# Two-layer transformer with cross-attention, expert-routed self-attention and mixture-of-experts feed-forward

A Trainium2 kernel in raw Bass, and a series of changes to it. Each change is traced through the code, then its result is given.

The kernel handles the batch in groups of four, and each engine runs its own `Fori` loop over the `NG` groups. The sync engine loads inputs and stores the output, the tensor engine does matmuls and transposes into PSUM, ScalarE does exponentials, GELU and copies out of PSUM, and the vector engine and GPSIMD do masks, sums, softmax maxima, routing and norms. Activations pass through SBUF buffers `X[0]` to `X[4]`, and the PSUM tensors `psS`, `psO`, `psX` and `psY` are used again in every phase. All order between engines comes from semaphores that only count upward: `at(g, name, n)` turns a count within a group into a threshold by adding `g * per[name]`, where `per` holds the increments each semaphore receives per group.

## The inputs

The reference program's inputs, by name, type and shape:

~~~text
x: float32 [64, 128, 128]
ctx_1024: float32 [64, 120, 128]
mask_Bx1xSxS2_if1: int32 [64, 1, 128, 120]
L0_xattn_Wk: float32 [128, 128]
L0_xattn_Wv: float32 [128, 128]
L0_xattn_bv: float32 [128]
L0_xattn_Wq: float32 [128, 128]
L0_xattn_bq: float32 [128]
L0_xattn_Wo: float32 [128, 128]
L0_xattn_bo: float32 [128]
L0_ffn_Wq: float32 [4, 128, 128]
L0_ffn_bq: float32 [4, 128]
L0_ffn_Wk: float32 [4, 128, 128]
L0_ffn_bk: float32 [4, 128]
L0_ffn_Wv: float32 [4, 128, 128]
L0_ffn_bv: float32 [4, 128]
L0_ffn_Wg1: float32 [128, 128]
L0_ffn_bg1: float32 [128]
L0_ffn_Wg2: float32 [128, 4]
L0_ffn_bg2: float32 [4]
L0_ffn_Wo: float32 [128, 128]
L0_ffn_bo: float32 [128]
L1_xattn_Wq: float32 [128, 128]
L1_xattn_bq: float32 [128]
L1_xattn_Wk: float32 [128, 128]
L1_xattn_bk: float32 [128]
L1_xattn_Wv: float32 [128, 128]
L1_xattn_bv: float32 [128]
L1_xattn_Wo: float32 [128, 128]
L1_xattn_bo: float32 [128]
L1_ffn_router_w: float32 [8, 128]
L1_ffn_w1: float32 [8, 256, 128]
L1_ffn_b1: float32 [8, 256]
L1_ffn_w2: float32 [8, 128, 256]
L1_ffn_b2: float32 [8, 128]
~~~

## The kernel

This version passes the check below. Parts that the changes do not touch are left out, as marked.

~~~python
from contextlib import ExitStack
import numpy as np
import concourse.bass as bass
from concourse import mybir
ALU = mybir.AluOpType
ACT = mybir.ActivationFunctionType
AX_X = mybir.AxisListType.X
F32 = mybir.dt.float32
BF16 = mybir.dt.bfloat16
I32 = mybir.dt.int32
P = 128
GROUP = 4
HEADS = 16
DH = P // HEADS
HALF = HEADS // 2
VW = 32
EPS = 1e-5
BIG = 1e30
MASKED = -60000.0
HUGE = 3e38
UNITS = 2 * GROUP
PARTS = (0, 64, 96)
def build(nc, d):
    B, TOK, C = d["x"].shape
    KEYS = d["ctx"].shape[1]
    E0 = d["ffn_bg2"].shape[1]
    E1, HID = d["moe_b1"].shape[1] , d["moe_b1"].shape[2] * P
    FC = HID // P
    NG = B // GROUP
    ctx = ExitStack()
    per = {}
    def sb(name, shape, dt=F32):
        return ctx.enter_context(nc.sbuf_tensor(name, shape, dt))
    def sem(name, per_group=0):
        s = ctx.enter_context(nc.semaphore(name))
        per[name] = per_group
        due[name] = s
        return s
    due = {}
    def at(g, name, n):
        return g * per[name] + n
    with ctx:
        ident = sb("ident", [P, P])
        identb = sb("identb", [P, P], BF16)
        sel = sb("sel", [P, HEADS, P], BF16)
        hmask = sb("hmask", [P, HEADS])
        tri = sb("tri", [P, E1, E1])
        xa_w = sb("xa_w", [P, 4, P])
        xa_b = sb("xa_b", [P, 3])
        bvrep = sb("bvrep", [P, P])
# ... lines 51 to 70 left out
        X = [sb(f"X{i}", [P, GROUP, P]) for i in range(5)]
        XB = [sb(f"XB{i}", [P, GROUP, P]) for i in range(3)]
        ctx_in = sb("ctx_in", [P, GROUP, P])
        msk_in = sb("msk_in", [P, GROUP, KEYS], I32)
        CT = sb("CT", [P, GROUP, P])
# ... lines 76 to 87 left out
        XT = sb("XT", [P, GROUP, P])
# ... lines 89 to 135 left out
        psS = [ctx.enter_context(nc.psum_tensor(f"psS{i}", [P, 2, 512], F32)) for i in range(2)]
        psO = [ctx.enter_context(nc.psum_tensor(f"psO{i}", [P, 512], F32)) for i in range(2)]
        psX = ctx.enter_context(nc.psum_tensor("psX", [P, 512], F32))
        psY = ctx.enter_context(nc.psum_tensor("psY", [P, 512], F32))
        def four(t):
            return t[:, :].rearrange("p (b c) -> p b c", b=GROUP)
# ... lines 142 to 198 left out
        mp_s = sem("mp_s", 2 * 4)
        st_p = sem("st_p", 2 * UNITS)
        pr_s = sem("pr_s", 2 * UNITS)
        pv_p = sem("pv_p", 2 * UNITS)
        oa_s = sem("oa_s", 2 * GROUP)
        ew_v = sem("ew_v", 1)
        ew_s = sem("ew_s", 1)
        to_p = sem("to_p", 2 * GROUP)
        os_s = sem("os_s", 2 * GROUP)
        or_s = sem("or_s", 2 * GROUP)
        at_s = sem("at_s", 2 * GROUP)
        at_p = sem("at_p", 2 * GROUP)
        atT_s = sem("atT_s", 2 * GROUP)
        out_p = sem("out_p", 2 * GROUP)
        cr_s = sem("cr_s", 2)
        cr_p = sem("cr_p", 1)
        c32_s = sem("c32_s", 1)
        cp_s = sem("cp_s", 4)
        h_p = sem("h_p", E1 * FC)
        cb_p = sem("cb_p", E1)
        h_s = sem("h_s", E1 * FC)
        hs_s = sem("hs_s", E1 * FC)
        y_p = sem("y_p", E1 * FC)
        block = ctx.enter_context(nc.Block())
        LOADS = [(ident, "ident"), (identb, "identb"), (sel, "sel"), (hmask, "hmask"), (tri, "tri"),
                 (xa_w, "xa_w"), (xa_b, "xa_b"), (bvrep, "bvrep"), (brow, "brow"), (ff_w, "ff_w"),
                 (ff_b, "ff_b"), (ff_g1, "ff_g1"), (ff_bg1, "ff_bg1"), (ff_g2, "ff_g2"),
                 (ff_bg2, "ff_bg2"), (ff_wo, "ff_wo"), (xb_w, "xb_w"), (xb_b, "xb_b"), (mo_r, "mo_r"),
                 (mo_w1, "mo_w1"), (mo_b1, "mo_b1"), (mo_w2, "mo_w2")]
        BROADCAST = {"bvrep": P, "ff_bg2": E0, "brow": 3 * P, "tri": E1 * E1}
        ALL_CONSTS = 16 * (len(LOADS) + 1)
        FILLS = 6
        @block.sync
        def _(sp):
            for tile, name in LOADS:
                src = d[name]
                if name in ("ff_bg2", "brow"):
                    sp.dma_start(tile[:], src.partition_broadcast(P)).then_inc(consts, 16)
                else:
                    sp.dma_start(tile[:], src).then_inc(consts, 16)
            sp.wait_ge(fills, FILLS)
            sp.dma_start(mo_b2[0:E1, :], d["mo_b2"]).then_inc(consts, 16)
            with sp.Fori(0, NG) as g:
                first = sp.snap(g * GROUP)
                x_before = sp.snap(g * per["x_new"])
                mask_before = sp.snap(g * per["mzs"])
                x_after = sp.snap(g * per["x_new"] + per["x_new"])
                sp.wait_ge(x_new, x_before)
                sp.dma_start(X[0][:], d["x"][bass.ds(first, GROUP), :, :]
                             .rearrange("b t c -> t b c")).then_inc(x_in, 16)
                sp.wait_ge(ctp, g)
                sp.dma_start(ctx_in[0:KEYS, :, :], d["ctx"][bass.ds(first, GROUP), :, :]
                             .rearrange("b t c -> t b c")).then_inc(c_in, 16)
                sp.wait_ge(mzs, mask_before)
                sp.dma_start(msk_in[:], d["mask"][bass.ds(first, GROUP), :, :]
                             .rearrange("b t k -> t b k")).then_inc(m_in, 16)
                sp.wait_ge(x_new, x_after)
                sp.dma_start(d["out"][bass.ds(first, GROUP), :, :].rearrange("b t c -> t b c"),
                             X[4][:]).then_inc(x_out, 16)
            sp.wait_ge(x_out, 16 * NG)
        @block.gpsimd
        def _(gp):
            nc.gpsimd.memset(mo_b2[:], 0.0).then_inc(fills, 1)
            nc.gpsimd.memset(vz[:], 0.0).then_inc(fills, 1)
            nc.gpsimd.memset(mr[:], 0.0).then_inc(fills, 1)
            nc.gpsimd.memset(powm[:], -0.5).then_inc(fills, 1)
            nc.gpsimd.memset(epst[:], EPS).then_inc(fills, 1)
            gp.wait_ge(fills, 5)
            vpair = vz[:].rearrange("p b (m u) w -> p (b m) u w", u=2)
            nc.gpsimd.memset(vpair[:, :, 0, DH:DH + 1], 1.0)
            nc.gpsimd.memset(vpair[:, :, 1, 16 + DH:16 + DH + 1], 1.0).then_inc(fills, 1)
            gp.wait_ge(consts, ALL_CONSTS)
            with gp.Fori(0, NG) as g:
                def rstd_of(layer):
                    gp.wait_ge(ln_s, at(g, "ln_s", 2 * layer + 2))
                    nc.gpsimd.tensor_tensor(ve[:], mv[:, :, 1], epst[:], ALU.add).then_inc(ln_v, 1)
                    gp.wait_ge(ln_v, at(g, "ln_v", layer + 1))
                    nc.gpsimd.tensor_tensor(rstd[:], ve[:], powm[:], ALU.pow).then_inc(ln_r, 1)
                def add_bias(i):
                    bias = bo_a[:] if i == 0 else brow[:, i, :]
                    nc.gpsimd.tensor_tensor(XB[i][:], X[i][:],
                                            bias.rearrange("p (o c) -> p o c", o=1).broadcast_to([P, GROUP, P]),
                                            ALU.add).then_inc(xbs, 1)
                def mask_heads(which):
                    for b in range(2, GROUP):
                        if which == 0:
                            gp.wait_ge(q_s, at(g, "q_s", b + 1))
                        else:
                            gp.wait_ge(q_s, at(g, "q_s", GROUP + 1))
                        nc.gpsimd.tensor_tensor(
                            qm[:, b, :, :],
                            qt[:, b, :].rearrange("p (o t) -> p o t", o=1).broadcast_to([P, HEADS, P]),
                            hmask[:].rearrange("p (h o) -> p h o", o=1).broadcast_to([P, HEADS, P]),
                            ALU.mult).then_inc(qm_g, 1)
                gp.wait_ge(x_in, at(g, "x_in", 16))
                rstd_of(0)
                gp.wait_ge(fold_s, 2)
                add_bias(0)
                rstd_of(1)
                add_bias(1)
                mask_heads(0)
                rstd_of(2)
                add_bias(2)
                mask_heads(1)
                rstd_of(3)
        @block.scalar
        def _(act):
            act.wait_ge(consts, ALL_CONSTS)
            act.wait_ge(fills, FILLS)
            act.wait_ge(fold_p, 2)
            nc.scalar.activation(wvo[:], psX[:, 0:P], ACT.Copy).then_inc(fold_s, 1)
            with act.Fori(0, NG) as g:
                def xt_copy(layer):
                    act.wait_ge(xtp, at(g, "xtp", layer + 1))
                    nc.scalar.activation(XT[:], four(psY), ACT.Copy).then_inc(xts, 1)
                def top_exp(which, n):
                    act.wait_ge(tk, at(g, "tk", 11 * which + 7))
                    nc.scalar.activation(le[:, :, 0:n], ld[:, :, 0:n], ACT.Exp).then_inc(le_s, 1)
                def heads(which, nk):
                    for n in range(UNITS + 3):
                        if n < UNITS:
                            act.wait_ge(st_p, at(g, "st_p", which * UNITS + n + 1))
                            if n >= 2:
                                act.wait_ge(pv_p, at(g, "pv_p", which * UNITS + n - 1))
                            nc.scalar.activation(pr[n % 2][0:nk], psS[n % 2][0:nk].rearrange(
                                "p a (h t) -> p (a h) t", t=P), ACT.Exp).then_inc(pr_s, 1)
                        if n % 2 == 0 and n >= 2:
                            b = n // 2 - 1
                            if b < GROUP:
                                act.wait_ge(pv_p, at(g, "pv_p", which * UNITS + 2 * b + 2))
                                if b >= 2:
                                    act.wait_ge(to_p, at(g, "to_p", which * GROUP + b - 1))
                                nc.scalar.activation(oa[b % 2][:], psO[b % 2][:, 0:2 * P].rearrange(
                                    "p (a t) -> p a t", a=2), ACT.Copy).then_inc(oa_s, 1)
                        if n >= 4 and n % 2 == 0:
                            transposed_out(which, n // 2 - 2)
                def transposed_out(which, b):
                    bias = ff_bv(b) if which == 0 else xb_b[:, 2:3]
                    act.wait_ge(at_p, at(g, "at_p", which * GROUP + b + 1))
                    act.wait_ge(out_p, at(g, "out_p", which * GROUP + b))
                    nc.scalar.activation(attT[:], psY[:, 0:P], ACT.Identity, bias=bias).then_inc(atT_s, 1)
                def ff_bv(b):
                    return bc[:, b, 2:3]
                act.wait_ge(ctp, at(g, "ctp", 1))
                nc.scalar.activation(CT[:, :, 0:KEYS], four(psX)[:, :, 0:KEYS], ACT.Copy).then_inc(cts, 1)
                xt_copy(0)
                act.wait_ge(ka_p, at(g, "ka_p", 1))
                nc.scalar.activation(ka[:, :, 0:KEYS], four(psO[1])[:, :, 0:KEYS], ACT.Copy).then_inc(ka_s, 1)
                act.wait_ge(va_p, at(g, "va_p", 1))
                nc.scalar.activation(va[0:KEYS], four(psX)[0:KEYS], ACT.Copy).then_inc(va_s, 1)
                act.wait_ge(nma_s, at(g, "nma_s", 1))
                for b in range(GROUP):
                    nc.scalar.activation(pa[:, b, 0:KEYS], psS[0][:, 0, b * P:b * P + KEYS], ACT.Exp,
                                         bias=nma[:, b:b + 1], accum_out=dena[:, b:b + 1]).then_inc(pa_s, 1)
                act.wait_ge(pta_p, at(g, "pta_p", 1))
                nc.scalar.activation(pta[0:KEYS], four(psY)[0:KEYS], ACT.Copy).then_inc(pta_s, 1)
                xt_copy(1)
                act.wait_ge(g1_p, at(g, "g1_p", 1))
                nc.scalar.activation(g1[:], psX[:, 0:GROUP], ACT.Relu, bias=ff_bg1[:, 0:1],
                                     scale=1.0 / TOK).then_inc(g1_s, 1)
                top_exp(0, E0)
                act.wait_ge(k_p, at(g, "k_p", 1))
                act.wait_ge(bc_s, at(g, "bc_s", 2))
                for b in range(GROUP):
                    nc.scalar.activation(kt[:, b, :], psO[1][:, b * P:(b + 1) * P], ACT.Identity,
                                         bias=bc[:, b, 1:2]).then_inc(k_s, 1)
                def v_copy(which, nk):
                    act.wait_ge(v_p, at(g, "v_p", which + 1))
                    src = psX[0:nk, :].rearrange("p (n u r) -> p n u r", u=2, r=DH)
                    dst = vz[0:nk].rearrange("p b (m u) w -> p (b m) u w", u=2)
                    for u in range(2):
                        nc.scalar.activation(dst[:, :, u, 16 * u:16 * u + DH], src[:, :, u, :],
                                             ACT.Copy).then_inc(v_s, 1)
                v_copy(0, TOK)
                heads(0, TOK)
                xt_copy(2)
                act.wait_ge(k_p, at(g, "k_p", 2))
                nc.scalar.activation(kt[:, :, 0:KEYS], four(psO[1])[:, :, 0:KEYS], ACT.Identity,
                                     bias=xb_b[:, 1:2]).then_inc(k_s, 1)
                v_copy(1, KEYS)
                act.wait_ge(ew_v, at(g, "ew_v", 1))
                nc.scalar.activation(ew[:], ew0[:], ACT.Exp).then_inc(ew_s, 1)
                heads(1, KEYS)
                xt_copy(3)
                top_exp(1, E1)
                for n in range(E1 * FC):
                    act.wait_ge(h_p, at(g, "h_p", n + 1))
                    if n >= 2:
                        act.wait_ge(hs_s, at(g, "hs_s", n - 1))
                    nc.scalar.activation(hid[n % 2][:], psS[n % 2][:, 0, :], ACT.Gelu,
                                         bias=mo_b1[:, n // FC, n % FC:n % FC + 1]).then_inc(h_s, 1)
        @block.vector
        def _(ve_):
# ... lines 392 to 394 left out
            dve.wait_ge(fold_s, 1)
            nc.vector.tensor_tensor(bo_a[:], psX[:, P:2 * P], brow[:, 0, :], ALU.add).then_inc(fold_s, 1)
            with dve.Fori(0, NG) as g:
                def layernorm(layer):
                    if layer == 0:
                        dve.wait_ge(x_in, at(g, "x_in", 16))
                    else:
                        dve.wait_ge(x_new, at(g, "x_new", layer * GROUP))
                    for b in range(GROUP):
                        last = nc.vector.bn_stats(bst[:, b, :], X[layer][:, b, :])
# ... lines 405 to 415 left out
                def bc3(ap, n, m):
                    return ap.broadcast_to([P, GROUP, n, m])
                def top2(which, n):
                    base = 11 * which
                    step = [base]
                    def then(ins):
                        ins.then_inc(tk, 1)
                        step[0] += 1
                        dve.wait_ge(tk, at(g, "tk", step[0]))
                    dve.wait_ge(lg_p, at(g, "lg_p", which + 1))
                    src = psX[:, 0:GROUP * n].rearrange("p (b e) -> p b e", b=GROUP)
                    L = lg[:, :, 0:n]
# ... lines 428 to 435 left out
                    T = tri[:, 0:n, 0:n].rearrange("p (o e) f -> p o e f", o=1).broadcast_to([P, GROUP, n, n])
# ... lines 437 to 452 left out
                def mask_heads(which):
                    for b in range(2):
                        nc.vector.tensor_tensor(
                            qm[:, b, :, :],
                            qt[:, b, :].rearrange("p (o t) -> p o t", o=1).broadcast_to([P, HEADS, P]),
                            hmask[:].rearrange("p (h o) -> p h o", o=1).broadcast_to([P, HEADS, P]),
                            ALU.mult).then_inc(qm_v, 1)
                def parts(counter, n0, src):
                    nc.vector.tensor_copy(mp[:], src[:]).then_inc(counter, 1)
                    dve.wait_ge(counter, n0(1))
                    nc.vector.tensor_tensor(mres[64:P], src[64:P], mp[64:P], ALU.subtract).then_inc(counter, 1)
                    dve.wait_ge(counter, n0(2))
                    nc.vector.tensor_copy(mp[64:P], mres[64:P]).then_inc(counter, 1)
                    dve.wait_ge(counter, n0(3))
                    nc.vector.tensor_tensor(mp[96:P], mres[96:P], mp[96:P], ALU.subtract).then_inc(counter, 1)
                def maxima(which, nk):
                    for n in range(UNITS):
                        b, half = n // 2, n % 2
                        dve.wait_ge(s_p, at(g, "s_p", which * UNITS + n + 1))
                        src = psS[n % 2][:].rearrange("p a (h t) -> p (a h) t", h=4)[:, :, 0:nk] if nk == P \
                            else psS[n % 2][:, :, 0:4 * nk].rearrange("p a (h t) -> p a h t", h=4)
# ... lines 474 to 476 left out
                        nc.vector.tensor_reduce(dst, src, AX_X, ALU.max, negate=True).then_inc(nm_s, 1)
                    dve.wait_ge(nm_s, at(g, "nm_s", (which + 1) * UNITS))
                    if which == 1:
                        for b in range(GROUP):
# ... lines 481 to 491 left out
                def head_out(which, b):
                    i = which * GROUP + b
                    dve.wait_ge(to_p, at(g, "to_p", i + 1))
                    O = psX[:, 0:2 * P].rearrange("p (h w) -> p h w", w=16)
                    if which == 1:
                        if b == 0:
                            dve.wait_ge(ew_s, at(g, "ew_s", 1))
                        M = psX[:, 2 * P:4 * P].rearrange("p (h w) -> p h w", w=16)
                        nc.vector.tensor_tensor(mvt[:], M, ew[:, b, :].rearrange(
                            "p (h o) -> p h o", o=1).broadcast_to([P, HEADS, 16]), ALU.mult).then_inc(os_s, 1)
                        dve.wait_ge(os_s, at(g, "os_s", 2 * b + 1))
                        nc.vector.tensor_tensor(osum[:], O, mvt[:], ALU.add).then_inc(os_s, 1)
                        dve.wait_ge(os_s, at(g, "os_s", 2 * b + 2))
                        O = osum[:]
                    nc.vector.reciprocal(orec[:], O[:, :, DH]).then_inc(or_s, 1)
                    dve.wait_ge(or_s, at(g, "or_s", i + 1))
                    dve.wait_ge(at_p, at(g, "at_p", i))
                    nc.vector.tensor_tensor(att[:], O[:, :, 0:DH], orec[:].rearrange(
                        "p (h o) -> p h o", o=1).broadcast_to([P, HEADS, DH]), ALU.mult).then_inc(at_s, 1)
                def head_add(which, b):
                    i = which * GROUP + b
                    dve.wait_ge(out_p, at(g, "out_p", i + 1))
                    dve.wait_ge(xbs, at(g, "xbs", which + 2))
                    nc.vector.tensor_tensor(X[which + 2][:, b, :], psX[:, 0:P], XB[which + 1][:, b, :],
                                            ALU.add).then_inc(x_new, 1)
                dve.wait_ge(m_in, at(g, "m_in", 16))
                nc.vector.tensor_scalar(mz[:], msk_in[:], 0.0, None, ALU.is_equal).then_inc(mzs, 1)
                dve.wait_ge(mzs, at(g, "mzs", 1))
                nc.vector.tensor_scalar(mbig[:], mz[:], -BIG, None, ALU.mult).then_inc(mzs, 1)
                nc.vector.tensor_reduce(anym[:], mz[:], AX_X, ALU.max).then_inc(mzs, 1)
                dve.wait_ge(mzs, at(g, "mzs", 3))
                nc.vector.tensor_scalar(floor0[:], anym[:], -HUGE, HUGE, ALU.mult, ALU.add).then_inc(mzs, 1)
                dve.wait_ge(mzs, at(g, "mzs", 4))
                nc.vector.tensor_scalar(floor[:], floor0[:], -MASKED, None, ALU.add).then_inc(mzs, 1)
                dve.wait_ge(mtp, at(g, "mtp", 1))
                nc.vector.tensor_copy(mzT[0:KEYS], four(psO[0])[0:KEYS]).then_inc(mts, 1)
                dve.wait_ge(mts, at(g, "mts", 1))
                nc.vector.tensor_scalar(mbigT[0:KEYS], mzT[0:KEYS], -BIG, None, ALU.mult).then_inc(mts, 1)
# ... lines 530 to 541 left out
                for b in range(GROUP):
                    nc.vector.scalar_tensor_tensor(out=X[1][:, b, :], in0=psX[:, b * P:(b + 1) * P],
                                                   scalar=rda[:, b:b + 1], in1=XB[0][:, b, :],
                                                   op0=ALU.mult, op1=ALU.add).then_inc(x_new, 1)
                layernorm(1)
                dve.wait_ge(xts, at(g, "xts", 2))
                nc.vector.tensor_reduce(pooled[:], XT[:], AX_X, ALU.add).then_inc(pool_s, 1)
                dve.wait_ge(g1_s, at(g, "g1_s", 1))
                nc.vector.tensor_copy(g1r[:], g1[:].rearrange("p (b o) -> p b o", o=1)
# ... lines 551 to 568 left out
                dve.wait_ge(bc_s, at(g, "bc_s", 2))
                dve.wait_ge(q_p, at(g, "q_p", 1))
                for b in range(GROUP):
                    nc.vector.tensor_scalar(qt[:, b, :], psO[0][:, b * P:(b + 1) * P], bc[:, b, 0:1],
# ... lines 573 to 579 left out
                layernorm(2)
                dve.wait_ge(q_p, at(g, "q_p", 2))
                nc.vector.tensor_scalar(qt[:], four(psO[0]), xb_b[:, 0:1], float(DH) ** -0.5, ALU.add,
                                        ALU.mult).then_inc(q_s, 1)
# ... lines 584 to 590 left out
                top2(1, E1)
                nc.vector.tensor_copy(mr[:, :, 0:E1], wgt[:]).then_inc(cr_s, 1)
                hi = mr[:, :, 64:P].rearrange("p b (s w) -> p b s w", s=2)[:, :, :, 0:E1]
                nc.vector.tensor_copy(hi, wgt[:].rearrange("p b (o h) -> p b o h", o=1)
                                      .broadcast_to([P, GROUP, 2, E1])).then_inc(cr_s, 1)
                dve.wait_ge(cr_p, at(g, "cr_p", 1))
                nc.vector.tensor_copy(ct32[:], four(psY)).then_inc(c32_s, 1)
                parts(cp_s, lambda k: at(g, "cp_s", k), four(psY))
                for n in range(E1 * FC):
                    dve.wait_ge(h_s, at(g, "h_s", n + 1))
                    dve.wait_ge(cb_p, at(g, "cb_p", n // FC + 1))
                    if n >= 2:
                        dve.wait_ge(y_p, at(g, "y_p", n - 1))
                    nc.vector.tensor_tensor(hsc[n % 2][:], psS[(n // FC) % 2][:, 1, :], hid[n % 2][:],
                                            ALU.mult).then_inc(hs_s, 1)
                dve.wait_ge(y_p, at(g, "y_p", E1 * FC))
                dve.wait_ge(x_out, g * per["x_out"])
                for b in range(GROUP):
                    nc.vector.tensor_tensor(X[4][:, b, :], psO[0][:, b * P:(b + 1) * P], X[3][:, b, :],
                                            ALU.add).then_inc(x_new, 1)
        @block.tensor
        def _(pe):
            def mm(out, lhsT, rhs, start=True, stop=True, **kw):
                return nc.tensor.matmul(out, lhsT, rhs, start=start, stop=stop, **kw)
            pe.wait_ge(consts, ALL_CONSTS)
            pe.wait_ge(fills, FILLS)
            mm(psX[:, 0:P], xa_w[:, 2, :], xa_w[:, 3, :]).then_inc(fold_p, 1)
            mm(psX[:, P:2 * P], bvrep[:], xa_w[:, 3, :]).then_inc(fold_p, 1)
            pe.wait_ge(fold_s, 2)
            with pe.Fori(0, NG) as g:
                def transpose_x(layer):
                    for b in range(GROUP):
                        pe.wait_ge(ln_n, at(g, "ln_n", layer * GROUP + b + 1))
                        last = nc.tensor.transpose(psY[:, b * P:(b + 1) * P], xn[:, b, :], ident[:])
                    last.then_inc(xtp, 1)
                    pe.wait_ge(xts, at(g, "xts", layer + 1))
                def masked_v(b):
                    v = vz[0:KEYS, b, :, :].rearrange("p (m u) w -> p m (u w)", u=2)
                    for u in range(2):
                        o = psX[:, 2 * P:4 * P].rearrange("p (m u w) -> p m u w", u=2, w=16)[:, :, u, :]
                        mm(o, mzT[0:KEYS, b, :], v[:, :, u * (VW + 16):u * (VW + 16) + 16])
                def heads(which, nk):
                    w = P if nk == P else nk
                    for n in range(UNITS):
                        b, half = n // 2, n % 2
                        if b < 2:
                            pe.wait_ge(qm_v, at(g, "qm_v", 2 * which + b + 1))
                        else:
                            pe.wait_ge(qm_g, at(g, "qm_g", 2 * which + b - 1))
                        if n >= 2:
                            pe.wait_ge(nm_s, at(g, "nm_s", which * UNITS + n - 1))
                        for a in range(2):
                            if which == 1:
                                mm(psS[n % 2][:, a, 0:4 * w], identb[:], mbig[:, b, :].rearrange(
                                    "p (o k) -> p o k", o=1).broadcast_to([P, 4, nk]), stop=False,
                                    skip_group_check=True)
                            for j in range(4):
                                h = half * HALF + 4 * a + j
                                last = mm(psS[n % 2][:, a, j * w:j * w + nk], qm[:, b, h, :], kt[:, b, 0:nk],
                                          start=which == 0, skip_group_check=which == 1)
                        last.then_inc(s_p, 1)
                    pe.wait_ge(mr_s, at(g, "mr_s", 2 * which + 2))
                    for b in range(GROUP):
                        last = nc.tensor.transpose(psY[:, b * P:(b + 1) * P], mr[:, b, :], ident[:])
                    last.then_inc(mp_p, 1)
                    pe.wait_ge(mp_s, at(g, "mp_s", 4 * which + 4))
                    for n in range(UNITS + 4):
                        if n < UNITS:
                            b, half = n // 2, n % 2
                            if n >= 2:
                                pe.wait_ge(pr_s, at(g, "pr_s", which * UNITS + n - 1))
                            for a in range(2):
                                if which == 1:
                                    mm(psS[n % 2][0:nk, a, :], identb[0:nk, 0:nk], mbigT[0:nk, b, :].rearrange(
                                        "p (o t) -> p o t", o=1).broadcast_to([nk, 4, P]), stop=False,
                                        skip_group_check=True)
                                for j in range(4):
                                    h = half * HALF + 4 * a + j
                                    o = psS[n % 2][0:nk, a, j * P:(j + 1) * P]
                                    mm(o, kt[:, b, 0:nk], qm[:, b, h, :], start=which == 0, stop=False,
                                       skip_group_check=which == 1)
                                    last = mm(o, sel[:, h, 0:nk], mp[:, b, :], start=False,
                                              skip_group_check=which == 1)
                            last.then_inc(st_p, 1)
                        if n % 2 == 1 and n >= 5:
                            output(which, (n - 5) // 2)
                        if 1 <= n <= UNITS:
                            values(which, nk, n - 1)
                        if n % 2 == 1 and 3 <= n <= UNITS + 1:
                            heads_back(which, (n - 3) // 2)
                        if n % 2 == 0 and n >= 4:
                            i = which * GROUP + n // 2 - 2
                            pe.wait_ge(at_s, at(g, "at_s", i + 1))
                            nc.tensor.transpose(psY[:, 0:P], att[:].rearrange("p h c -> p (h c)"),
                                                ident[:]).then_inc(at_p, 1)
                def values(which, nk, m):
                    b, half = m // 2, m % 2
                    pe.wait_ge(pr_s, at(g, "pr_s", which * UNITS + m + 1))
                    if m >= 4 and half == 0:
                        pe.wait_ge(oa_s, at(g, "oa_s", which * GROUP + b - 1))
                    for u in range(2):
                        for j in range(4):
                            hh = 2 * j + u
                            last = mm(psO[b % 2][32 * j:32 * j + VW, half * P:(half + 1) * P],
                                      vz[0:nk, b, half * HALF + hh, :], pr[m % 2][0:nk, hh, :],
                                      start=u == 0, stop=u == 1)
                    last.then_inc(pv_p, 1)
                def heads_back(which, b):
                    i = which * GROUP + b
                    pe.wait_ge(oa_s, at(g, "oa_s", i + 1))
                    if b >= 1:
                        pe.wait_ge(x_new, at(g, "x_new", (which + 1) * GROUP + b))
                    if which == 1:
                        masked_v(b)
                    for half in range(2):
                        last = nc.tensor.transpose(psX[:, half * P:(half + 1) * P],
                                                   oa[b % 2][:, half, :], ident[:])
                    last.then_inc(to_p, 1)
                def output(which, b):
                    i = which * GROUP + b
                    pe.wait_ge(atT_s, at(g, "atT_s", i + 1))
                    wo = ff_wo[:] if which == 0 else xb_w[:, 3, :]
                    mm(psX[:, 0:P], attT[:], wo).then_inc(out_p, 1)
                pe.wait_ge(c_in, at(g, "c_in", 16))
                for b in range(GROUP):
                    last = nc.tensor.transpose(psX[:, b * P:b * P + KEYS], ctx_in[0:KEYS, b, :],
                                               ident[0:KEYS, 0:KEYS])
                last.then_inc(ctp, 1)
                pe.wait_ge(mzs, at(g, "mzs", 1))
                pe.wait_ge(x_new, g * per["x_new"])
                for b in range(GROUP):
                    last = nc.tensor.transpose(psO[0][0:KEYS, b * P:(b + 1) * P], mz[:, b, :], ident[:])
                last.then_inc(mtp, 1)
                pe.wait_ge(cts, at(g, "cts", 1))
                mm(four(psO[1])[:, :, 0:KEYS], xa_w[:, 1, :], CT[:, :, 0:KEYS]).then_inc(ka_p, 1)
                for b in range(GROUP):
                    last = mm(psX[0:KEYS, b * P:(b + 1) * P], CT[:, b, 0:KEYS], wvo[:])
                last.then_inc(va_p, 1)
                transpose_x(0)
                pe.wait_ge(mts, at(g, "mts", 1))
                mm(psO[0][:], xa_w[:, 0, :], XT[:].rearrange("p b t -> p (b t)")).then_inc(qa_p, 1)
                pe.wait_ge(qa_s, at(g, "qa_s", 1))
                pe.wait_ge(ka_s, at(g, "ka_s", 1))
                for b in range(GROUP):
                    last = mm(psS[0][:, 0, b * P:b * P + KEYS], qa[:, b, :], ka[:, b, 0:KEYS])
                last.then_inc(sa_p, 1)
                for b in range(GROUP):
# ... lines 738 to 742 left out
                for b in range(GROUP):
                    last = mm(psX[:, b * P:(b + 1) * P], pta[0:KEYS, b, :], va[0:KEYS, b, :])
                last.then_inc(oa_p, 1)
                transpose_x(1)
                pe.wait_ge(pool_s, at(g, "pool_s", 1))
                pe.wait_ge(x_new, at(g, "x_new", GROUP))
                mm(psX[:, 0:GROUP], ff_g1[:], pooled[:]).then_inc(g1_p, 1)
                pe.wait_ge(g1r_s, at(g, "g1r_s", 1))
                for b in range(GROUP):
                    last = mm(psX[:, b * E0:(b + 1) * E0], g1r[:, b, :], ff_g2[:])
                last.then_inc(lg_p, 1)
                for b in range(GROUP):
                    pe.wait_ge(wc_s, at(g, "wc_s", (E0 - 1) * GROUP + b + 1))
                    mq = mm(psO[0][:, b * P:(b + 1) * P], wc[:, b, 0:P], XT[:, b, :])
                    mk = mm(psO[1][:, b * P:(b + 1) * P], wc[:, b, P:2 * P], XT[:, b, :])
                    mv_ = mm(psX[:, b * P:(b + 1) * P], XT[:, b, :], wc[:, b, 2 * P:3 * P])
                mq.then_inc(q_p, 1)
                mk.then_inc(k_p, 1)
                mv_.then_inc(v_p, 1)
                pe.wait_ge(k_s, at(g, "k_s", GROUP))
                pe.wait_ge(v_s, at(g, "v_s", 2))
                heads(0, TOK)
                transpose_x(2)
                mm(psO[0][:], xb_w[:, 0, :], XT[:].rearrange("p b t -> p (b t)")).then_inc(q_p, 1)
                mm(four(psO[1])[:, :, 0:KEYS], xb_w[:, 1, :], CT[:, :, 0:KEYS]).then_inc(k_p, 1)
                for b in range(GROUP):
                    last = mm(psX[0:KEYS, b * P:(b + 1) * P], CT[:, b, 0:KEYS], xb_w[:, 2, :])
                last.then_inc(v_p, 1)
                pe.wait_ge(k_s, at(g, "k_s", GROUP + 1))
                pe.wait_ge(v_s, at(g, "v_s", 4))
# ... lines 773 to 777 left out
                def hidden(n):
                    if n >= 2:
                        pe.wait_ge(h_s, at(g, "h_s", n - 1))
                    mm(psS[n % 2][:, 0, :], mo_w1[:, n // FC, (n % FC) * P:(n % FC + 1) * P],
                       XT[:].rearrange("p b t -> p (b t)")).then_inc(h_p, 1)
                def combine(e):
                    if e >= 2:
                        pe.wait_ge(hs_s, at(g, "hs_s", (e - 1) * FC))
                    mm(psS[e % 2][:, 1, :], sel[:, e, :], mp[:].rearrange("p b t -> p (b t)")).then_inc(cb_p, 1)
                hidden(0)
                hidden(1)
                pe.wait_ge(cr_s, at(g, "cr_s", 2))
                for b in range(GROUP):
                    last = nc.tensor.transpose(psY[:, b * P:(b + 1) * P], mr[:, b, :], ident[:])
# ... lines 792 to 794 left out
                for b in range(GROUP):
                    mm(psO[0][:, b * P:(b + 1) * P], ct32[:, b, :], mo_b2[:], start=b == 0, stop=False,
                       skip_group_check=True)
                for n in range(E1 * FC):
                    if n + 2 < E1 * FC:
                        hidden(n + 2)
                    if n % FC == 0 and n // FC + 1 < E1:
                        combine(n // FC + 1)
                    pe.wait_ge(hs_s, at(g, "hs_s", n + 1))
                    for b in range(GROUP):
                        last = mm(psO[0][:, b * P:(b + 1) * P], hsc[n % 2][:, b * P:(b + 1) * P],
                                  mo_w2[:, n // FC, n % FC, :], start=False, stop=n == E1 * FC - 1,
                                  skip_group_check=True)
                    last.then_inc(y_p, 1)
def lay_out(inputs):
    f = {k: np.asarray(v) for k, v in inputs.items()}
    T = np.ascontiguousarray
    w1, w2 = f["L1_ffn_w1"], f["L1_ffn_w2"]
    E1, HID, _ = w1.shape
    FC = HID // P
    sel = np.zeros((P, HEADS, P), np.float32)
    for h in range(HEADS):
        for p0 in PARTS:
            sel[p0 + h, h, :] = 1.0
    hmask = np.zeros((P, HEADS), np.float32)
    for h in range(HEADS):
        hmask[h * DH:(h + 1) * DH, h] = 1.0
    tri = np.zeros((P, E1, E1), np.float32)
    for e in range(E1):
        tri[:, e, :e] = 1.0
    bf = mybir.dt.np(BF16)
    eye = np.eye(P, dtype=np.float32)
    a = {
        "x": f["x"], "ctx": f["ctx_1024"], "mask": f["mask_Bx1xSxS2_if1"].reshape(f["x"].shape[0], P, -1),
        "ident": eye, "identb": eye.astype(bf), "sel": sel.astype(bf), "hmask": hmask, "tri": tri,
        "xa_w": T(np.stack([f["L0_xattn_Wq"].T, f["L0_xattn_Wk"].T, f["L0_xattn_Wv"], f["L0_xattn_Wo"].T], 1)),
        "xa_b": T(np.stack([f["L0_xattn_bq"], f["L0_xattn_bv"], f["L0_xattn_bv"]], 1)),
        "bvrep": T(np.broadcast_to(f["L0_xattn_bv"][:, None], (P, P))),
        "brow": T(np.stack([f["L0_xattn_bo"], f["L0_ffn_bo"], f["L1_xattn_bo"]])),
        "ff_w": T(np.concatenate([f["L0_ffn_Wq"], f["L0_ffn_Wk"], f["L0_ffn_Wv"]], 2).transpose(1, 0, 2)),
        "ff_b": T(np.stack([f["L0_ffn_bq"], f["L0_ffn_bk"], f["L0_ffn_bv"]]).transpose(2, 0, 1)),
        "ff_g1": f["L0_ffn_Wg1"], "ff_bg1": T(f["L0_ffn_bg1"][:, None]), "ff_g2": f["L0_ffn_Wg2"],
        "ff_bg2": f["L0_ffn_bg2"], "ff_wo": f["L0_ffn_Wo"],
        "xb_w": T(np.stack([f["L1_xattn_" + w].T for w in ("Wq", "Wk", "Wv", "Wo")], 1)),
        "xb_b": T(np.stack([f["L1_xattn_" + b] for b in ("bq", "bk", "bv")], 1)),
        "mo_r": T(f["L1_ffn_router_w"].T), "mo_w1": T(w1.transpose(2, 0, 1)),
        "mo_b1": T(f["L1_ffn_b1"].reshape(E1, FC, P).transpose(2, 0, 1)),
        "mo_w2": T(w2.reshape(E1, P, FC, P).transpose(3, 0, 2, 1)), "mo_b2": f["L1_ffn_b2"],
    }
    return a
def kernel(**inputs):
# ... lines 846 to 849 left out
    for name, a in lay_out(inputs).items():
        arrays[f"in_{name}"] = a
        d[name] = nc.dram_tensor(f"in_{name}", a.shape, mybir.dt.from_np(a.dtype), kind="ExternalInput").ap()
    d["out"] = nc.dram_tensor("out_x", d["x"].shape, F32, kind="ExternalOutput").ap()
    class Shaped:
        def __init__(self, shape):
            self.shape = shape
# ... lines 857 to 863 left out
~~~

## The check

Each version is built for the chip and then run in the instruction-level simulator with its race detector on. The run must end, and the outputs must be finite and agree with the reference within bounds. A version can fail by a data race (a PSUM bank conflict among them), a semaphore race, a deadlock, NaN or inf, wrong values, a read of memory that it has not written, or a refusal by the build. The simulator fills memory that was never written with NaN and refuses most reads of bytes that still belong to an earlier tile.

## Change 1, to the kernel above

~~~diff
--- before.py
+++ after.py
@@ -505,7 +505,8 @@
                         O = osum[:]
                     nc.vector.reciprocal(orec[:], O[:, :, DH]).then_inc(or_s, 1)
                     dve.wait_ge(or_s, at(g, "or_s", i + 1))
-                    dve.wait_ge(at_p, at(g, "at_p", i))
+                    if i >= 1:
+                        dve.wait_ge(at_p, at(g, "at_p", i))
                     nc.vector.tensor_tensor(att[:], O[:, :, 0:DH], orec[:].rearrange(
                         "p (h o) -> p h o", o=1).broadcast_to([P, HEADS, DH]), ALU.mult).then_inc(at_s, 1)
                 def head_add(which, b):
@@ -717,7 +718,7 @@
                                                ident[0:KEYS, 0:KEYS])
                 last.then_inc(ctp, 1)
                 pe.wait_ge(mzs, at(g, "mzs", 1))
-                pe.wait_ge(x_new, g * per["x_new"])
+                pe.wait_ge(x_new, at(g, "x_new", 0))
                 for b in range(GROUP):
                     last = nc.tensor.transpose(psO[0][0:KEYS, b * P:(b + 1) * P], mz[:, b, :], ident[:])
                 last.then_inc(mtp, 1)
~~~

The vector engine's wait on `at_p` in `head_out` is now issued only when `i >= 1`, and the tensor engine's group-start wait on `x_new` is written through `at`. Two things are to be checked: whether the previous group's last transpose of `att` is ordered before the write of `att` at `i == 0`, and whether `at(g, "x_new", 0)` gives the threshold `g * per["x_new"]`.

`head_out` writes `att` on the vector engine, and the tensor engine reads it in the transpose that raises `at_p`. At `i == 0` the dropped wait asked for `8 * g`, the previous groups' transposes. Ahead of the write there still stands `dve.wait_ge(to_p, at(g, "to_p", i + 1))`, which asks for `8 * g + 1`. That count needs the transposes of `heads_back(0, 0)` in group `g`, queued behind every transpose of `att` from group `g - 1`. A transpose is a matmul, and the Trainium skill's page "TensorE: Matmul & The Clock Gate" states that matmuls complete in program order. So the old `att` has been read when `to_p` arrives. For `i` from 1 to 7 the `at_p` wait is kept.

`at` returns `g * per[name] + n`, and `n` is 0 here. The threshold is `g * per["x_new"]` for every `g`. The transposes of `mz` into `psO[0]` still wait for the previous group's adds out of `psO[0]` into `X[4]`.

Verdict: it passes the check.

Result: the version passed the check.

## Change 2, to the kernel above

~~~diff
--- before.py
+++ after.py
@@ -753,12 +753,13 @@
                 last.then_inc(lg_p, 1)
                 for b in range(GROUP):
                     pe.wait_ge(wc_s, at(g, "wc_s", (E0 - 1) * GROUP + b + 1))
-                    mq = mm(psO[0][:, b * P:(b + 1) * P], wc[:, b, 0:P], XT[:, b, :])
-                    mk = mm(psO[1][:, b * P:(b + 1) * P], wc[:, b, P:2 * P], XT[:, b, :])
-                    mv_ = mm(psX[:, b * P:(b + 1) * P], XT[:, b, :], wc[:, b, 2 * P:3 * P])
-                mq.then_inc(q_p, 1)
-                mk.then_inc(k_p, 1)
-                mv_.then_inc(v_p, 1)
+                    mm(psO[0][:, b * P:(b + 1) * P], wc[:, b, 0:P], XT[:, b, :])
+                    mm(psO[1][:, b * P:(b + 1) * P], wc[:, b, P:2 * P], XT[:, b, :])
+                    last = mm(psX[:, b * P:(b + 1) * P], XT[:, b, :], wc[:, b, 2 * P:3 * P])
+                last.then_inc(v_p, 1)
+                last = nc.tensor.transpose(psY[:, 0:P], ident[:], ident[:])
+                last.then_inc(q_p, 1)
+                nc.tensor.transpose(psY[:, 0:P], ident[:], ident[:]).then_inc(k_p, 1)
                 pe.wait_ge(k_s, at(g, "k_s", GROUP))
                 pe.wait_ge(v_s, at(g, "v_s", 2))
                 heads(0, TOK)
~~~

The `v_p` increment stays on the last value matmul, while the `q_p` and `k_p` increments move to two added transposes of `ident` into `psY[:, 0:P]`. Two things are to be checked: whether `psY` holds nothing that is still to be read when these transposes write it, and whether `q_p` and `k_p` rise only after all four matmuls into `psO[0]` and `psO[1]` have completed.

`transpose_x(1)` fills `psY`, ScalarE's `xt_copy(1)` reads all of it, and the tensor engine then stands at `pe.wait_ge(xts, at(g, "xts", layer + 1))` until that copy is complete. From there to the added lines its matmuls write only `psX`, `psO[0]` and `psO[1]`. `psY` therefore holds nothing still to be read. The identity left in its first 128 columns is overwritten by the transposes of `mr` in `heads(0, TOK)`, and `mp_p` is raised after those.

`q_p` and `k_p` are each still raised once at this point. Both added transposes are queued after the twelve matmuls of the `b` loop. The Trainium skill's page "TensorE: Matmul & The Clock Gate" states that matmuls, which transposes are, complete in program order, so all four blocks in `psO[0]` and all four in `psO[1]` are finished before either count rises. The transposes wait on no semaphore, so the `q_p` and `k_p` waits on the vector engine and ScalarE are met before `pe.wait_ge(k_s, at(g, "k_s", GROUP))` needs their work.

Verdict: it passes the check.

Result: the version passed the check.

## Change 3, on top of change 2

~~~diff
--- before.py
+++ after.py
@@ -218,7 +218,7 @@
         cb_p = sem("cb_p", E1)
         h_s = sem("h_s", E1 * FC)
         hs_s = sem("hs_s", E1 * FC)
-        y_p = sem("y_p", E1 * FC)
+        y_p = sem("y_p", E1 * FC + 1)
         block = ctx.enter_context(nc.Block())
         LOADS = [(ident, "ident"), (identb, "identb"), (sel, "sel"), (hmask, "hmask"), (tri, "tri"),
                  (xa_w, "xa_w"), (xa_b, "xa_b"), (bvrep, "bvrep"), (brow, "brow"), (ff_w, "ff_w"),
@@ -332,6 +332,7 @@
                                     "p (a t) -> p a t", a=2), ACT.Copy).then_inc(oa_s, 1)
                         if n >= 4 and n % 2 == 0:
                             transposed_out(which, n // 2 - 2)
+                    transposed_out(which, GROUP - 1)
                 def transposed_out(which, b):
                     bias = ff_bv(b) if which == 0 else xb_b[:, 2:3]
                     act.wait_ge(at_p, at(g, "at_p", which * GROUP + b + 1))
@@ -600,10 +601,10 @@
                     dve.wait_ge(h_s, at(g, "h_s", n + 1))
                     dve.wait_ge(cb_p, at(g, "cb_p", n // FC + 1))
                     if n >= 2:
-                        dve.wait_ge(y_p, at(g, "y_p", n - 1))
+                        dve.wait_ge(y_p, at(g, "y_p", n))
                     nc.vector.tensor_tensor(hsc[n % 2][:], psS[(n // FC) % 2][:, 1, :], hid[n % 2][:],
                                             ALU.mult).then_inc(hs_s, 1)
-                dve.wait_ge(y_p, at(g, "y_p", E1 * FC))
+                dve.wait_ge(y_p, at(g, "y_p", E1 * FC + 1))
                 dve.wait_ge(x_out, g * per["x_out"])
                 for b in range(GROUP):
                     nc.vector.tensor_tensor(X[4][:, b, :], psO[0][:, b * P:(b + 1) * P], X[3][:, b, :],
@@ -672,45 +673,40 @@
                                     last = mm(o, sel[:, h, 0:nk], mp[:, b, :], start=False,
                                               skip_group_check=which == 1)
                             last.then_inc(st_p, 1)
-                        if n % 2 == 1 and n >= 5:
-                            output(which, (n - 5) // 2)
                         if 1 <= n <= UNITS:
-                            values(which, nk, n - 1)
-                        if n % 2 == 1 and 3 <= n <= UNITS + 1:
-                            heads_back(which, (n - 3) // 2)
-                        if n % 2 == 0 and n >= 4:
-                            i = which * GROUP + n // 2 - 2
+                            m = n - 1
+                            b, half = m // 2, m % 2
+                            pe.wait_ge(pr_s, at(g, "pr_s", which * UNITS + m + 1))
+                            if m >= 4 and half == 0:
+                                pe.wait_ge(oa_s, at(g, "oa_s", which * GROUP + b - 1))
+                            for u in range(2):
+                                for j in range(4):
+                                    hh = 2 * j + u
+                                    last = mm(psO[b % 2][32 * j:32 * j + VW, half * P:(half + 1) * P],
+                                              vz[0:nk, b, half * HALF + hh, :], pr[m % 2][0:nk, hh, :],
+                                              start=u == 0, stop=u == 1)
+                            last.then_inc(pv_p, 1)
+                        if n % 2 == 1 and n >= 3 and (n - 3) // 2 < GROUP:
+                            b = (n - 3) // 2
+                            i = which * GROUP + b
+                            pe.wait_ge(oa_s, at(g, "oa_s", i + 1))
+                            if b >= 1:
+                                pe.wait_ge(x_new, at(g, "x_new", (which + 1) * GROUP + b))
+                            for half in range(2):
+                                last = nc.tensor.transpose(psX[:, half * P:(half + 1) * P],
+                                                           oa[b % 2][:, half, :], ident[:])
+                            if which == 1:
+                                masked_v(b)
+                            last = pe.nop() if False else last
+                            nc.tensor.transpose(psX[:, P:2 * P], oa[b % 2][:, 1, :], ident[:]).then_inc(to_p, 1)
                             pe.wait_ge(at_s, at(g, "at_s", i + 1))
+                            if b >= 1:
+                                pe.wait_ge(atT_s, at(g, "atT_s", i))
                             nc.tensor.transpose(psY[:, 0:P], att[:].rearrange("p h c -> p (h c)"),
                                                 ident[:]).then_inc(at_p, 1)
-                def values(which, nk, m):
-                    b, half = m // 2, m % 2
-                    pe.wait_ge(pr_s, at(g, "pr_s", which * UNITS + m + 1))
-                    if m >= 4 and half == 0:
-                        pe.wait_ge(oa_s, at(g, "oa_s", which * GROUP + b - 1))
-                    for u in range(2):
-                        for j in range(4):
-                            hh = 2 * j + u
-                            last = mm(psO[b % 2][32 * j:32 * j + VW, half * P:(half + 1) * P],
-                                      vz[0:nk, b, half * HALF + hh, :], pr[m % 2][0:nk, hh, :],
-                                      start=u == 0, stop=u == 1)
-                    last.then_inc(pv_p, 1)
-                def heads_back(which, b):
-                    i = which * GROUP + b
-                    pe.wait_ge(oa_s, at(g, "oa_s", i + 1))
-                    if b >= 1:
-                        pe.wait_ge(x_new, at(g, "x_new", (which + 1) * GROUP + b))
-                    if which == 1:
-                        masked_v(b)
-                    for half in range(2):
-                        last = nc.tensor.transpose(psX[:, half * P:(half + 1) * P],
-                                                   oa[b % 2][:, half, :], ident[:])
-                    last.then_inc(to_p, 1)
-                def output(which, b):
-                    i = which * GROUP + b
-                    pe.wait_ge(atT_s, at(g, "atT_s", i + 1))
-                    wo = ff_wo[:] if which == 0 else xb_w[:, 3, :]
-                    mm(psX[:, 0:P], attT[:], wo).then_inc(out_p, 1)
+                            pe.wait_ge(atT_s, at(g, "atT_s", i + 1))
+                            wo = ff_wo[:] if which == 0 else xb_w[:, 3, :]
+                            mm(psX[:, 0:P], attT[:], wo).then_inc(out_p, 1)
                 pe.wait_ge(c_in, at(g, "c_in", 16))
                 for b in range(GROUP):
                     last = nc.tensor.transpose(psX[:, b * P:b * P + KEYS], ctx_in[0:KEYS, b, :],
@@ -807,6 +803,7 @@
                                   mo_w2[:, n // FC, n % FC, :], start=False, stop=n == E1 * FC - 1,
                                   skip_group_check=True)
                     last.then_inc(y_p, 1)
+                nc.tensor.transpose(psY[:, 0:P], ident[:], ident[:]).then_inc(y_p, 1)
 def lay_out(inputs):
     f = {k: np.asarray(v) for k, v in inputs.items()}
     T = np.ascontiguousarray
~~~

The tensor engine's `heads` now runs each batch's transposes and output matmul within one step, ScalarE gains a closing `transposed_out` call, and `y_p` gains one increment per group. Two things are to be checked: whether ScalarE can reach the `transposed_out` behind each `atT_s` wait without an `st_p` that the tensor engine issues later, and whether `atT_s` rises by exactly `per["atT_s"]` per group.

In `heads(0, TOK)` at `g = 0` the tensor engine raises `st_p` to 4 by step `n = 3`. In that step it also serves `b = 0`: `oa_s` is 1, it raises `to_p`, and after `at_s` it raises `at_p` to 1. It then stands at `pe.wait_ge(atT_s, at(g, "atT_s", i + 1))`, asking for 1. ScalarE raises `atT_s` in `transposed_out(which, n // 2 - 2)`, first reached at its own `n = 4`. That step opens with `act.wait_ge(st_p, at(g, "st_p", which * UNITS + n + 1))`, asking for 5. The tensor engine raises `st_p` to 5 in step 4, behind its wait. Each engine waits for the other, and neither moves.

ScalarE's loop already calls `transposed_out` at `n` = 4, 6, 8 and 10, for all four batches. The added `transposed_out(which, GROUP - 1)` is a fifth call, so `atT_s` would rise by 10 per group against a declared 8, and `attT` would be written again. This second fault lies after the loop, where ScalarE is never let through, so the circle is met first.

Verdict: it deadlocks.

Result: the version deadlocked.

~~~text
DeadlockException: Deadlock detected!
simulate(): machine quiescent with 43 timeline(s) still parked — deadlock:
  core 0 I-104: parked on SemWait { wait: SyncWait { sync_type: semaphore, id: 134, ant_name: Some("x_new"), wait_mode: sem_ge_reg, wait_value: None, wait_reg: Some("SP_tmp_101") }, receive_overhead_ns: 0 }
  core 0 I-1386: parked on DeviceAcquire { device: Engine { engine: PE, component: WAIT_STAGE }, role: OTHER, parts: DeviceParts { mask: 65535, mode: 0 } }
  core 0 I-1386: parked on SemWait { wait: SyncWait { sync_type: semaphore, id: 169, ant_name: Some("atT_s"), wait_mode: sem_ge_reg, wait_value: None, wait_reg: Some("PE_tmp_1377") }, receive_overhead_ns: 29 }
  core 0 I-1388: parked on DeviceAcquire { device: Engine { engine: PE, component: WAIT_STAGE }, role: OTHER, parts: DeviceParts { mask: 65535, mode: 0 } }
[cut]
~~~
